# A change to a kernel

A Trainium2 kernel in raw Bass. Each change is traced through the code before it is run; then its result is given, and at the end why.

## The inputs

From the reference program:

~~~python
kernel_name = 'mk_prb_d1_jaxref_r4_9bbe10'
~~~

The reference program's inputs, by name, type and shape:

~~~text
L0_attn_x: float32 [2, 2048, 512]
L0_attn_Wq: float32 [512, 512]
L0_attn_bq: float32 [512]
L0_attn_Wk: float32 [512, 64]
L0_attn_bk: float32 [64]
L0_attn_Wv: float32 [512, 64]
L0_attn_bv: float32 [64]
L0_attn_Wo: float32 [512, 512]
L0_attn_bo: float32 [512]
L0_ffn_gate_w: float32 [512, 8]
L0_ffn_w_gate: float32 [8, 512, 352]
L0_ffn_w_up: float32 [8, 512, 352]
L0_ffn_w_down: float32 [8, 352, 512]
L0_ffn_sw_gate: float32 [512, 704]
L0_ffn_sw_up: float32 [512, 704]
L0_ffn_sw_down: float32 [704, 512]
~~~

## The kernel

This version passes the check below. Parts that the changes do not touch are left out, as marked.

~~~python
from contextlib import ExitStack
import concourse.bass as bass
from concourse import mybir
from concourse.alu_op_type import AluOpType as ALU
ACT = mybir.ActivationFunctionType
AX = mybir.AxisListType
F32 = mybir.dt.float32
F32R = mybir.dt.float32r
BF16 = mybir.dt.bfloat16
I32 = mybir.dt.int32
P = 128
MASKED = -3.0e38
EPS = 1e-5
def layer_kernel(nc, x, Wq, bq, Wk, bk, Wv, bv, Wo, bo, gate_w, w_gate, w_up, w_down,
                 sw_gate, sw_up, sw_down, out):
    B, T, D = x.shape
    E, _, H = w_gate.shape
    HS = sw_gate.shape[1]
    KV = Wk.shape[1]
    DH = 32
    NKV = KV // DH
    TILES = B * T // P
# ... lines 23 to 27 left out
    SLOT_TILES = 2 * B * T // P + E
    HG = P // DH
    GROUPS = D // P
    QB = 512
    NQB = T // QB
# ... lines 33 to 37 left out
    assert HG == 4 and QB == 4 * P and NKV == 2 and GROUPS == 2 * NKV and S_REST == 64
# ... lines 39 to 46 left out
    slot_d = dram("slot_token_scratch", (SLOT_TILES * P, 1), I32)
    ys_d = dram("slot_out_scratch", (SLOT_TILES * P, D))
# ... lines 49 to 51 left out
    def tile(view, t):
        if isinstance(t, int):
            return view[t]
        return view[bass.ds(t, 1)].rearrange("a p d -> (a p) d")
    def wait(eng, sem, value):
        if not isinstance(value, int) or value > 0:
            eng.wait_ge(sem, value)
    def wait_apart(eng, sem, value, passed):
        if not isinstance(value, int) or value > 0:
# ... lines 61 to 63 left out
    with outer:
# ... lines 65 to 76 left out
        expert_of = keep("expert_of", [P, SLOT_TILES], I32)
        with ExitStack() as ctx:
# ... lines 79 to 140 left out
            def has(t):
                if not isinstance(t, int):
# ... lines 143 to 146 left out
            def _(sp):
# ... lines 148 to 157 left out
                def next_x(t):
                    sp.wait_ge(xn_done, t)
                    if not isinstance(t, int) or t < TILES:
# ... lines 161 to 239 left out
            def _(dve):
# ... lines 241 to 282 left out
                def body(t):
# ... lines 284 to 312 left out
                    if before:
                        dve.wait_ge(dn_done, t)
                        dve.wait_ge(xr_ready, t)
                        if not (isinstance(t, int) and t < 2):
# ... lines 317 to 320 left out
            def _(pe):
                def product(dst, lhs, rhs, chunks, k_rows=None):
                    n, last = 0, 3 * chunks - 1
                    for c in range(chunks):
                        rows = P if k_rows is None or c < chunks - 1 else k_rows
                        for a, b in ((0, 0), (0, 1), (1, 0)):
                            ins = pe.matmul(dst, lhs[a][0:rows, c, :], rhs[b](c, rows), start=(n == 0),
                                            stop=(n == last))
# ... lines 329 to 340 left out
                def body(t):
                    before, here, after = has(t)
                    if here:
                        if isinstance(t, int) and t == 0:
# ... lines 345 to 356 left out
                    if here:
                        if isinstance(t, int) and t == 0:
# ... lines 359 to 371 left out
                    if before:
                        if isinstance(t, int) and t == 1:
                            pe.wait_ge(w_lo, 4)
                        pe.wait_ge(hTl_done, t)
                        if not (isinstance(t, int) and t < 2):
# ... lines 377 to 379 left out
        with ExitStack() as ctx:
# ... lines 381 to 388 left out
            tile_start = sb("tile_start", [P, SLOT_TILES])
            score = sb("score", [P, TILES, E])
            tmp = sb("tmp", [P, TILES, E])
            left = sb("left", [P, TILES, E])
# ... lines 393 to 395 left out
            upto = sb("upto", [P, TILES, E])
# ... lines 397 to 400 left out
            owner = sb("owner", [P, E, SLOT_TILES])
            slot_f = sb("slot_f", [P, 2, TILES])
            zero_slots = sb("zero_slots", [P, SLOT_TILES], I32)
# ... lines 404 to 412 left out
            def _(pool):
                pool.iota(rank[:], [[-1, E]], base=E, channel_multiplier=0,
                          allow_small_or_imprecise_dtypes=True).then_inc(made, 1)
                pool.iota(tile_start[:], [[P, SLOT_TILES]], base=0, channel_multiplier=0,
# ... lines 417 to 437 left out
            def _(dve):
# ... lines 439 to 444 left out
                done(dve.tensor_reduce(col[:, 0, :], logits[:], AX.X, ALU.max))
                dve.tensor_tensor(tmp[:], logits[:], over_e(col[:, 0, :]), ALU.subtract).then_inc(score_ready, 1)
                dve.wait_ge(exp_done, 1)
                done(dve.tensor_reduce(col[:, 1, :], score[:], AX.X, ALU.add))
                done(dve.reciprocal(col[:, 2, :], col[:, 1, :]))
                done(dve.tensor_tensor(left[:], score[:], over_e(col[:, 2, :]), ALU.mult))
                dve.wait_ge(made, 7)
                for c in range(2):
                    done(dve.tensor_reduce(weight_of[:, c, :], left[:], AX.X, ALU.max))
                    done(dve.tensor_tensor(tmp[:], left[:], over_e(weight_of[:, c, :]), ALU.is_equal))
                    done(dve.tensor_tensor(tmp[:], tmp[:], rank[:].unsqueeze(1).to_broadcast([P, TILES, E]),
                                           ALU.mult))
                    done(dve.tensor_reduce(col[:, 0, :], tmp[:], AX.X, ALU.max))
                    done(dve.tensor_tensor(chosen[:, c], tmp[:], over_e(col[:, 0, :]), ALU.is_equal))
                    if c == 0:
                        done(dve.scalar_tensor_tensor(out=left[:], in0=chosen[:, 0], scalar=-2.0, in1=left[:],
                                                      op0=ALU.mult, op1=ALU.add))
                dve.tensor_tensor(both[:], chosen[:, 0], chosen[:, 1], ALU.add).then_inc(both_ready, 1)
                dve.wait_ge(counted, 2)
                done(dve.tensor_copy(whole[:], p_whole[:]))
                for e in range(E):
                    done(dve.tensor_tensor_scan(upto[:, :, e], whole[:, :, e], zeros[:], 0.0, ALU.add, ALU.add))
                done(dve.tensor_tensor(within[:], upto[:], whole[:], ALU.subtract))
                done(dve.tensor_tensor(within[:], within[:], p_within[:], ALU.add))
                done(dve.tensor_scalar_add(cnt_i[:, 0, :], upto[:, TILES - 1, :], float(P - 1)))
                done(dve.tensor_scalar(cnt_i[:, 1, :], cnt_i[:, 0, :], P.bit_length() - 1, None,
                                       ALU.logical_shift_right))
                done(dve.tensor_scalar(cnt[:, 0, :], cnt_i[:, 1, :], float(P), None, ALU.mult))
                done(dve.tensor_tensor_scan(cnt[:, 1, :], cnt[:, 0, :], zeros[:, 0:E], 0.0, ALU.add, ALU.add))
                done(dve.tensor_tensor(cnt[:, 2, :], cnt[:, 1, :], cnt[:, 0, :], ALU.subtract))
                done(dve.tensor_tensor(within[:], within[:],
                                       cnt[:, 2, :].unsqueeze(1).to_broadcast([P, TILES, E]), ALU.add))
                for c in range(2):
                    done(dve.tensor_tensor(tmp[:], chosen[:, c], within[:], ALU.mult))
                    done(dve.tensor_reduce(slot_f[:, c, :], tmp[:], AX.X, ALU.add))
                done(dve.tensor_copy(slot_of[:], slot_f[:]))
                done(dve.tensor_scalar(row_i[:, 0], slot_of[:], P.bit_length() - 1, None, ALU.logical_shift_right))
                done(dve.tensor_scalar(slot_f[:], slot_f[:], float(SLOT_TILES), None, ALU.mult))
                dve.scalar_tensor_tensor(out=row_i[:, 1], in0=row_i[:, 0], scalar=float(1 - P * SLOT_TILES),
                                         in1=slot_f[:], op0=ALU.mult, op1=ALU.add)
                done(dve.tensor_scalar(owner[:, 0, :], tile_start[:], cnt[:, 1, 0:1], None, ALU.is_ge))
                for e in range(1, E - 1):
                    done(dve.scalar_tensor_tensor(out=owner[:, e, :], in0=tile_start[:], scalar=cnt[:, 1, e:e + 1],
                                                  in1=owner[:, e - 1, :], op0=ALU.is_ge, op1=ALU.add))
                done(dve.tensor_copy(expert_of[:], owner[:, E - 2, :]))
        with ExitStack() as ctx:
            def sb(name, shape, dt=F32):
                return ctx.enter_context(nc.sbuf_tensor(name, shape, dt))
            def sem(name):
                return ctx.enter_context(nc.semaphore(name))
            UNITS = B * GROUPS
            k_next = sb("k_next", [QROWS, T], F32R)
            k_cur = sb("k_cur", [QROWS, T], F32R)
            v_cur = sb("v_cur", [P, KT, DH])
            ones = sb("ones_v", [P, DH])
            q_raw = sb("q_raw", [P, 2, 4, P])
            q_aug = sb("q_aug", [P, 2, 4, HG, QROWS], F32R)
            q_stack = sb("q_stack", [QROWS, 2, HG, T], F32R)
            chunk_max = sb("chunk_max", [P, 2, 4 * HG * NQB])
            row_max = sb("row_max", [P, 2, 4 * HG])
            probs = sb("probs", [P, 2, HG, QB])
            o_raw = sb("o_raw", [P, 2, QB])
            sum_raw = sb("sum_raw", [P, 2, QB])
            inv_sum = sb("inv_sum", [P, 2, QB])
            o_sb = sb("o_sb", [P, 2, QB])
            p_prep = ctx.enter_context(nc.psum_tensor("p_prep", [P, 2, 512], F32))
            p_sc = ctx.enter_context(nc.psum_tensor("p_sc", [P, HG, QB], F32))
            p_o = ctx.enter_context(nc.psum_tensor("p_o", [P, QB], F32))
            p_sum = ctx.enter_context(nc.psum_tensor("p_sum", [P, QB], F32))
            rows_set, k_loaded, kv_cur = sem("rows_set"), sem("k_loaded"), sem("kv_cur")
            q_loaded = [sem("q_loaded0"), sem("q_loaded1")]
            split_step, q_split = sem("split_step"), sem("q_split")
            prep_made, s_read, t_read = sem("prep_made"), sem("s_read"), sem("t_read")
            fin_step, max_done, aug_read = sem("fin_step"), sem("max_done"), sem("aug_read")
            sc_done, exp_done, pv_done = sem("sc_done"), sem("exp_done2"), sem("pv_done")
            o_out, inv_done, o_ready = sem("o_out"), sem("inv_done"), sem("o_ready")
            scattered, passed = sem("scattered"), sem("passed_a")
            o_stored = [sem("o_stored0"), sem("o_stored1")]
            def preparation():
                by_block = [[("s", qb, h_, qt, c) for h_ in range(HG) for qt in range(4) for c in range(qb + 1)]
# ... lines 525 to 532 stand in the diff
                    NUMBER[a] = len(NUMBER)
            ATOMS = len(NUMBER)
            ORDER = sorted(NUMBER, key=NUMBER.get)
            TURN, N_S, N_T = {}, 0, 0
            for a in ORDER:
                if a[0] == "s":
                    TURN[a], N_S = N_S, N_S + 1
                else:
                    TURN[a], N_T = N_T, N_T + 1
            STEPS = [(qb, kt) for qb in range(NQB) for kt in range(4 * (qb + 1))]
            NS = len(STEPS)
            assert ATOMS % 2 == 0 and NS % 2 == 0
            def q_first(qb, kt):
                return max(kt - 4 * qb, 0) * P
            def spread(work, over):
                cost = [QB - q_first(*STEPS[s]) for s in over]
                total, given, so_far, out_ = sum(cost), 0, 0, {}
                for s, c in zip(over, cost):
                    so_far += c
                    upto_ = -(-len(work) * so_far // total)
# ... lines 553 to 569 stand in the diff
                parts += [[("weigh", 0)], [], [("weigh", 1)]]
                own = any(ahead_by == 0 for ahead_by, _ in mine)
                gaps = 1 if own and more and STEPS[s + 1][1] == 0 else len(parts)
                out_ = []
                for j, part in enumerate(parts):
                    if j < gaps:
                        out_ += [("piece", x) for x in mine[len(mine) * j // gaps:len(mine) * (j + 1) // gaps]]
                    out_ += part
                return out_
            def units(eng, pair):
# ... lines 580 to 586 stand in the diff
            @block.sync
            def _(sp):
                sp.wait_ge(rows_set, 2)
                sp.dma_start(k_next[0:KROWS, :].bitcast(F32), k_d[:, 0, :]).then_inc(k_loaded, 16)
                def load_q(u, qb):
                    slot = qb % 2
                    wait(sp, q_split, 4 * u + qb - 1)
                    src = q_d.rearrange("t p d -> p t d")[:, bass.ds(u // GROUPS * KT + 4 * qb, 4),
                                                          bass.ds(u % GROUPS * P, P)]
                    sp.dma_start(q_raw[:, slot], src).then_inc(q_loaded[slot], 16)
                def store_o(u, qb):
                    sp.wait_ge(o_ready, 4 * u + qb + 1)
                    dst = at_d[bass.ds(u, 1), :, qb * QB:(qb + 1) * QB].rearrange("a p q -> (a p) q")
                    sp.dma_start(dst, o_sb[:, qb % 2]).then_inc(o_stored[qb % 2], 16)
                for qb in range(NQB):
                    load_q(0, qb)
                for qb in range(2):
                    load_q(1, qb)
                def pair(i, work):
                    for half in range(2):
                        u = 2 * i + half
                        if half == 0 and not (isinstance(i, int) and i == UNITS // 2 - 1):
                            sp.wait_ge(kv_cur, 2 * (i + 1))
                            if isinstance(i, int):
# ... lines 611 to 621 stand in the diff
                units(sp, pair)
                for s in o_stored:
                    sp.wait_ge(s, 16 * 2 * UNITS)
            @block.gpsimd
            def _(pool):
                def split(u, qb):
                    slot = qb % 2
                    pool.wait_ge(q_loaded[slot], 16 * (2 * u + qb // 2 + 1))
                    wait(pool, aug_read, 4 * u + qb - 1)
                    pool.sem_inc(passed, 1)
                    raw = q_raw[:, slot].rearrange("p t (h d) -> p t h d", h=HG)
                    pool.tensor_copy(q_aug[:, slot, :, :, 0:DH], raw).then_inc(split_step, 1)
                    pool.tensor_copy(q_aug[:, slot, :, :, 2 * DH:3 * DH], raw).then_inc(split_step, 1)
                    pool.wait_ge(split_step, 2 * (4 * u + qb + 1))
                    pool.tensor_tensor(q_aug[:, slot, :, :, DH:2 * DH], raw, q_aug[:, slot, :, :, 0:DH],
                                       ALU.subtract).then_inc(q_split, 1)
                def weigh_out(u, qb):
                    n, slot = 4 * u + qb, qb % 2
                    pool.wait_ge(inv_done, 4 * (n + 1))
                    wait(pool, o_stored[slot], 16 * (2 * u + qb // 2))
                    pool.tensor_tensor(o_sb[:, slot], o_raw[:, slot], inv_sum[:, slot], ALU.mult).then_inc(o_ready, 1)
                for qb in range(NQB):
                    split(0, qb)
                for c in range(2):
                    for t in range(TILES):
                        pool.indirect_dma_start(slot_d, bass.IndirectOffsetOnAxis(row_i[:, 1, c, t:t + 1], 0),
                                                token[:, t:t + 1], None).then_inc(scattered, 16)
                pool.wait_ge(scattered, 16 * 2 * TILES)
                def beside_unit(u, more):
                    weigh_out(u - 1, 0)
                    split(u, 2)
                    weigh_out(u - 1, 1)
                    split(u, 3)
                    weigh_out(u - 1, 2)
                    if more:
                        split(u + 1, 0)
                        split(u + 1, 1)
                    weigh_out(u - 1, 3)
                split(1, 0)
                split(1, 1)
                with pool.Fori(1, UNITS - 1) as u:
                    beside_unit(u, True)
                beside_unit(UNITS - 1, False)
                for qb in range(NQB):
                    weigh_out(UNITS - 1, qb)
            @block.scalar
            def _(act):
                def take_out(u, qb):
                    slot = qb % 2
                    act.wait_ge(pv_done, NS * u + starts[qb + 1])
                    wait(act, o_ready, 4 * u + qb - 1)
                    act.activation(o_raw[:, slot], p_o[:], ACT.Copy).then_inc(o_out, 1)
                    act.activation(sum_raw[:, slot], p_sum[:], ACT.Copy).then_inc(o_out, 1)
                def weights(u, s, pr):
                    q0 = q_first(*STEPS[s])
                    act.wait_ge(sc_done, 2 * (NS * u + s) + pr + 1)
                    wait(act, pv_done, NS * u + s - 1)
                    act.activation(probs[:, s % 2, 2 * pr:2 * pr + 2, q0:QB], p_sc[:, 2 * pr:2 * pr + 2, q0:QB],
                                   ACT.Exp, scale=SCALE).then_inc(exp_done, 1)
                def stack(u, parity, a):
                    n, qb, h_ = NUMBER[a], a[1], a[2]
                    r0, r1 = (0, KROWS) if a[0] == "t1" else (KROWS, QROWS)
                    act.wait_ge(prep_made, ATOMS * u + n + 1)
                    act.activation(q_stack[r0:r1, parity, h_, qb * QB:(qb + 1) * QB], p_prep[r0:r1, n % 2],
                                   ACT.Copy).then_inc(t_read, 1)
                for a in ahead:
                    if a[0] in ("t1", "t2"):
                        stack(0, 0, a)
                def pair(i, work):
                    act.wait_ge(k_loaded, 16 * (i + 1))
                    wait(act, pv_done, NS * 2 * i)
                    act.activation(k_cur[0:KROWS, :], k_next[0:KROWS, :].bitcast(F32), ACT.Copy).then_inc(kv_cur, 1)
                    for half in range(2):
                        u = 2 * i + half
                        for pr in range(2):
                            weights(u, 0, pr)
                        for s in range(NS):
                            for what, x in layout(s, work[half][s]):
                                if what == "scores" and x % 2 == 1:
                                    weights(u, s + 1, x // 2)
                                elif what == "piece" and x[1][0] in ("t1", "t2"):
                                    stack(u + x[0], (half + x[0]) % 2, x[1])
                            if s + 1 in starts:
                                take_out(u, STEPS[s][0])
                units(act, pair)
            @block.vector
            def _(dve):
                FIN_STEPS = 2
                def atom(u, a):
                    qb = a[1]
                    if a[0] == "fin":
                        base = FIN_STEPS * (4 * u + qb)
                        dve.wait_ge(s_read, N_S * u + TURN[("s", qb, HG - 1, 3, qb)] + 1)
                        n = 4 * HG * (qb + 1)
# ... lines 716 to 718 left out
                        rows = row_max[:, qb % 2].rearrange("p (h t) -> p t h", h=HG).unsqueeze(3)
# ... lines 720 to 724 left out
                    elif a[0] == "s":
# ... lines 726 to 745 left out
                for a in ahead:
                    atom(0, a)
                def pair(i, work):
                    wait(dve, pv_done, NS * 2 * i)
                    dve.tensor_copy(v_cur[:], v_all[:, bass.ds(2 * i // GROUPS * KT, KT),
                                                    bass.ds(i % NKV * DH, DH)]).then_inc(kv_cur, 1)
                    for half in range(2):
                        u = 2 * i + half
                        for s, (qb, kt) in enumerate(STEPS):
                            atoms = work[half][s]
                            if s in starts and not (isinstance(u, int) and u == 0 and s == 0):
                                cut = [len(atoms) * j // 4 for j in range(5)]
                                for j in range(4):
                                    invert(*((u, qb - 1) if s else (u - 1, NQB - 1)), j)
                                    beside_step(u, atoms[cut[j]:cut[j + 1]])
                            else:
                                beside_step(u, atoms)
                units(dve, pair)
                for j in range(4):
                    invert(UNITS - 1, NQB - 1, j)
            @block.tensor
            def _(pe):
                def atom(u, half, ahead_by, a):
                    if a[0] == "fin":
                        return
                    n, qb, slot, par = NUMBER[a], a[1], a[1] % 2, (half + ahead_by) % 2
                    u = u + ahead_by
                    before = ORDER[n - 2]
                    turns, read = (N_S, s_read) if before[0] == "s" else (N_T, t_read)
                    wait(pe, read, turns * (u if n >= 2 else u - 1) + TURN[before] + 1)
                    bank = p_prep[:, n % 2]
                    if a[0] == "s":
                        _, qb, h_, qt, c = a
                        pe.wait_ge(t_read, N_T * u + TURN[("t1", qb, h_)] + 1)
                        keys = keys_of(half, ahead_by) if keys_from is None else keys_from
                        q0 = qb * QB + qt * P
                        lhs = q_stack[0:KROWS, par, h_, q0:q0 + P]
                        if c < qb:
                            ins = pe.matmul(bank[:, 0:512], lhs, keys[0:KROWS, c * 512:(c + 1) * 512], start=True,
                                            stop=True)
                        else:
                            pe.matmul(bank[:, 0:(qt + 1) * P], lhs, keys[0:KROWS, c * 512:c * 512 + (qt + 1) * P],
                                      start=True, stop=False)
                            ins = pe.matmul(bank[:, qt * P:(qt + 1) * P], ident16[:], below16[:], start=False,
                                            stop=True)
                    else:
                        _, qb, h_ = a
                        if a[0] == "t1":
                            pe.wait_ge(q_split, 4 * u + qb + 1)
                            rows = KROWS
                        else:
                            pe.wait_ge(max_done, 4 * u + qb + 1)
                            rows = QROWS
                        for qt in range(4):
                            ins = pe.transpose(bank[0:rows, qt * P:(qt + 1) * P],
                                               q_aug[:, slot, qt, h_, 0:rows].bitcast(F32), ident[:])
                        if a[0] == "t2" and h_ == HG - 1:
                            ins.then_inc(prep_made, 1)
                            pe.wait_ge(prep_made, ATOMS * u + n + 1)
                            pe.sem_inc(aug_read, 1)
                            return
                    ins.then_inc(prep_made, 1)
                def scores(u, half, s, h_):
                    qb, kt = STEPS[s]
                    q0 = q_first(qb, kt)
                    if kt == 0 and h_ == 0:
                        pe.wait_ge(t_read, N_T * u + TURN[("t2", qb, HG - 1)] + 1)
                    if h_ % 2 == 0:
                        wait(pe, exp_done, 2 * (NS * u + s) + h_ // 2 - 1)
                    diagonal = kt >= 4 * qb
                    ins = pe.matmul(p_sc[:, h_, q0:QB], k_cur[:, kt * P:(kt + 1) * P],
                                    q_stack[:, half, h_, qb * QB + q0:(qb + 1) * QB], start=True,
                                    stop=not diagonal)
                    if diagonal:
                        ins = pe.matmul(p_sc[:, h_, q0:q0 + P], ident16[:], above16[:], start=False, stop=True)
                    if h_ % 2 == 1:
                        ins.then_inc(sc_done, 1)
                def weigh(u, s, dst, lhs):
                    qb, kt = STEPS[s]
                    q0 = q_first(qb, kt)
                    if dst is p_o:
                        pe.wait_ge(exp_done, 2 * (NS * u + s) + 2)
                        if kt == 0:
                            wait(pe, o_out, 2 * (4 * u + qb))
                    for h_ in range(HG):
                        ins = pe.matmul(dst[h_ * DH:(h_ + 1) * DH, q0:QB], lhs, probs[:, s % 2, h_, q0:QB],
                                        start=(kt == 0), stop=(s + 1 == starts[qb + 1]))
                    if dst is p_sum:
                        ins.then_inc(pv_done, 1)
                keys_from = k_next
                pe.wait_ge(rows_set, 3)
                pe.wait_ge(k_loaded, 16)
                for a in ahead:
                    atom(0, 0, 0, a)
                keys_from = None
                def pair(i, work):
                    pe.wait_ge(kv_cur, 2 * (i + 1))
                    for half in range(2):
# ... lines 844 to 850 stand in the diff
                                if what == "piece":
                                    atom(u, half, *x)
                                elif what == "scores":
                                    scores(u, half, s + 1, x)
                                elif x == 0:
                                    weigh(u, s, p_o, v_cur[:, STEPS[s][1], :])
                                else:
                                    weigh(u, s, p_sum, ones[:])
                units(pe, pair)
        with ExitStack() as ctx:
            def sb(name, shape, dt=F32):
                return ctx.enter_context(nc.sbuf_tensor(name, shape, dt))
            def pb(name, shape):
                return ctx.enter_context(nc.psum_tensor(name, shape, F32))
            def sem(name):
                return ctx.enter_context(nc.semaphore(name))
            w_gu = sb("w_gu", [P, E, DK, 2, H])
            w_dn = sb("w_dn", [P, E, HC, D])
            gu_h, gu_l = sb("gu_hr", [P, DK, 2, H], F32R), sb("gu_lr", [P, DK, 2, H], F32R)
            dn_h, dn_l = sb("dn_hr", [P, HC, D], F32R), sb("dn_lr", [P, HC, D], F32R)
            slot_token = sb("slot_token", [P, SLOT_TILES], I32)
            index = sb("index", [P, 2], I32)
            xg = sb("xg", [P, 2, D])
            xT_h, xT_l = sb("xT_hr", [P, DK, P], F32R), sb("xT_lr", [P, DK, P], F32R)
            act_g = sb("act_gr", [P, H])
            h = sb("h_r", [P, HC * P])
            hT_h, hT_l = sb("hT_hr", [P, HC, P], F32R), sb("hT_lr", [P, HC, P], F32R)
            ye = sb("ye", [P, D])
            p_x = pb("p_xr", [P, DK, P])
            p_g, p_u = pb("p_gr", [P, 512]), pb("p_ur", [P, 512])
            p_hT = pb("p_hTr", [P, HC, P])
            p_y = pb("p_yr", [P, D])
            w_loaded, slots_loaded, padded = sem("w_loaded_r"), sem("slots_loaded"), sem("padded")
            passed = sem("passed_r")
            passed_act, passed_dve, passed_pool = sem("passed_act"), sem("passed_dve"), sem("passed_pool")
            index_set, gathered = sem("index_set"), [sem("gathered0"), sem("gathered1")]
            gu_hi, gu_lo, gu_used = sem("gu_hi"), sem("gu_lo"), sem("gu_used")
            dn_hi, dn_lo = sem("dn_hi"), sem("dn_lo")
            xT_done, xTh_done, xTl_done = sem("xT_done_r"), sem("xTh_done_r"), sem("xTl_done_r")
            silu_done, h_done = sem("silu_done_r"), sem("h_done_r")
            hT_done, hTh_done, hTl_done = sem("hT_done_r"), sem("hTh_done_r"), sem("hTl_done_r")
            y_done, y_out, y_stored = sem("y_done_r"), sem("y_out_r"), sem("y_stored_r")
            W_DMAS = 4
            def both_slots(eng, body):
                body(0, 0)
                body(1, 1)
                with eng.Fori(1, SLOT_TILES // 2 - 1) as i:
                    body(2 * i, 0)
                    body(2 * i + 1, 1)
                body(SLOT_TILES - 2, 0)
                body(SLOT_TILES - 1, 1)
                body(SLOT_TILES, 0)
            def has(t):
                if not isinstance(t, int):
                    return True, True, True
                return t >= 1, t < SLOT_TILES, t + 1 < SLOT_TILES
            def expert(eng, t, passed_):
                eng.sem_inc(passed_, 1)
                return eng.value_load(expert_of[0:1, bass.ds(t, 1)], min_val=0, max_val=E - 1)
            assert SLOT_TILES % 2 == 0
            block = ctx.enter_context(nc.Block())
            @block.sync
            def _(sp):
                sp.dma_start(slot_token[:], slot_d.rearrange("(p t) o -> p (t o)", p=P)).then_inc(slots_loaded, 16)
                for e in range(E):
                    wait(sp, w_loaded, 16 * W_DMAS * e)
                    sp.dma_start(w_gu[:, e, :, 0, :], w_gate[e].rearrange("(k p) n -> p k n", p=P)
                                 ).then_inc(w_loaded, 16)
                    sp.dma_start(w_gu[:, e, :, 1, :], w_up[e].rearrange("(k p) n -> p k n", p=P)
                                 ).then_inc(w_loaded, 16)
                    sp.dma_start(w_dn[:, e, 0:HC - 1, :], w_down[e, 0:(HC - 1) * P, :].rearrange(
                        "(k p) n -> p k n", p=P)).then_inc(w_loaded, 16)
                    sp.dma_start(w_dn[0:H_REST, e, HC - 1, :], w_down[e, (HC - 1) * P:H, :]).then_inc(w_loaded, 16)
                with sp.Fori(0, SLOT_TILES) as t:
                    sp.wait_ge(y_out, t + 1)
                    sp.dma_start(tile(ys_t, t), ye[:]).then_inc(y_stored, 16)
                sp.wait_ge(y_stored, 16 * SLOT_TILES)
            @block.gpsimd
            def _(pool):
                pool.memset(h[:, H:HC * P], 0.0).then_inc(padded, 1)
                pool.wait_ge(slots_loaded, 16)
                def gather(t, k):
                    if not (isinstance(t, int) and t < 2):
                        pool.wait_ge(gathered[k], 16 * (t // 2))
                        wait_apart(pool, xT_done, t - 1, passed)
                    pool.tensor_copy(index[:, k:k + 1], slot_token[:, bass.ds(t, 1)]).then_inc(index_set, 1)
                    wait_apart(pool, index_set, t + 1, passed)
                    pool.indirect_dma_start(xg[:, k], None, xn_d, bass.IndirectOffsetOnAxis(index[:, k:k + 1], 0)
                                            ).then_inc(gathered[k], 16)
                gather(0, 0)
                gather(1, 1)
# ... lines 942 to 947 stand in the diff
                        pool.wait_ge(dn_hi, HC * t + c + 1)
# ... lines 949 to 956 stand in the diff
                def xT_hi(t):
                    act.wait_ge(xT_done, t + 1)
                    wait(act, gu_used, DK * t)
                    act.activation(xT_h[:], p_x[:], ACT.Copy).then_inc(xTh_done, 1)
                def weights_gu(t):
                    e = expert(act, t, passed_act)
                    act.wait_ge(w_loaded, 16 * W_DMAS * (e + 1))
                    for c in range(DK):
                        wait(act, gu_used, DK * (t - 1) + c + 1)
                        act.activation(gu_h[:, c], w_gu[:, bass.ds(e, 1), c].rearrange("p a b n -> p (a b) n"),
                                       ACT.Copy).then_inc(gu_hi, 1)
                def weights_dn(t):
                    e = expert(act, t, passed_act)
                    wait(act, y_done, t)
                    for c in range(HC):
                        r = P if c < HC - 1 else H_REST
                        act.activation(dn_h[0:r, c, :], w_dn[0:r, bass.ds(e, 1), c, :].rearrange(
                            "p a n -> p (a n)"), ACT.Copy).then_inc(dn_hi, 1)
                xT_hi(0)
                weights_gu(0)
                def body(t, k):
                    before, here, after = has(t)
                    if before:
                        act.wait_ge(hT_done, t)
                        act.activation(hT_h[:], p_hT[:], ACT.Copy).then_inc(hTh_done, 1)
                    if here:
                        act.wait_ge(gu_used, DK * (t + 1))
                        wait(act, h_done, t)
                        act.activation(act_g[:], p_g[:, 0:H], ACT.Silu).then_inc(silu_done, 1)
                    if after:
                        xT_hi(t + 1)
                        weights_gu(t + 1)
                    if before:
                        act.wait_ge(y_done, t)
                        if not (isinstance(t, int) and t < 2):
                            act.wait_ge(y_stored, 16 * (t - 1))
                        act.activation(ye[:], p_y[:], ACT.Copy).then_inc(y_out, 1)
                    if here:
                        weights_dn(t)
                both_slots(act, body)
            @block.vector
            def _(dve):
                dve.wait_ge(padded, 1)
                def xT_lo(t):
                    dve.wait_ge(xTh_done, t + 1)
                    dve.tensor_tensor(xT_l[:], p_x[:], xT_h[:], ALU.subtract).then_inc(xTl_done, 1)
                def weights_gu(t):
                    e = expert(dve, t, passed_dve)
                    for c in range(DK):
                        dve.wait_ge(gu_hi, DK * t + c + 1)
                        dve.tensor_tensor(gu_l[:, c], w_gu[:, bass.ds(e, 1), c].rearrange("p a b n -> p (a b) n"),
                                          gu_h[:, c], ALU.subtract).then_inc(gu_lo, 1)
                xT_lo(0)
                weights_gu(0)
                def body(t, k):
                    before, here, after = has(t)
                    if before:
                        dve.wait_ge(hTh_done, t)
                        dve.tensor_tensor(hT_l[:], p_hT[:], hT_h[:], ALU.subtract).then_inc(hTl_done, 1)
                    if here:
                        dve.wait_ge(silu_done, t + 1)
                        wait(dve, hT_done, t)
                        dve.tensor_tensor(h[:, 0:H], p_u[:, 0:H], act_g[:], ALU.mult).then_inc(h_done, 1)
                    if after:
                        xT_lo(t + 1)
                        weights_gu(t + 1)
                both_slots(dve, body)
            @block.tensor
            def _(pe):
                def transpose_x(t, k):
                    pe.wait_ge(gathered[k], 16 * (t // 2 + 1))
                    wait(pe, xTl_done, t)
                    for c in range(DK):
                        ins = pe.transpose(p_x[:, c, :], xg[:, k, c * P:(c + 1) * P], ident[:])
                    ins.then_inc(xT_done, 1)
                transpose_x(0, 0)
                def body(t, k):
                    before, here, after = has(t)
                    if before:
                        pe.wait_ge(h_done, t)
# ... lines 1037 to 1050 left out
                    if before:
                        pe.wait_ge(hTl_done, t)
                        if not (isinstance(t, int) and t < 2):
# ... lines 1054 to 1062 left out
        with ExitStack() as ctx:
# ... lines 1064 to 1067 left out
            RING = 4
# ... lines 1069 to 1073 left out
            index = sb("index_c", [P, RING, 2], I32)
# ... lines 1075 to 1093 left out
            def beyond(t, n):
                return not (isinstance(t, int) and t < n)
# ... lines 1096 to 1110 left out
            def _(pool):
                def body(t, k):
                    if beyond(t, RING):
                        wait_apart(pool, out_done, t - RING + 1, passed)
                    pool.tensor_copy(index[:, k, :], slot_of[:, :, bass.ds(t, 1)].rearrange("p c a -> p (c a)")
                                     ).then_inc(index_set, 1)
                    wait_apart(pool, index_set, t + 1, passed)
                    for c in range(2):
                        pool.indirect_dma_start(got[:, k, c, :], None, ys_d,
                                                bass.IndirectOffsetOnAxis(index[:, k, c:c + 1], 0)
# ... lines 1121 to 1136 left out
            def _(dve):
# ... lines 1138 to 1143 left out
                def body(t, k):
                    if not (isinstance(t, int) and t + 1 == TILES):
# ... lines 1146 to 1201 left out
~~~

## The check

Each version is built for the chip and then run in the instruction-level simulator with its race detector on. The run must end, and the outputs must be finite and agree with the reference within bounds. A version can fail by a data race, a semaphore race, a deadlock, NaN or inf, wrong values, a read of memory that it has not written, or a refusal by the build. The simulator fills memory that was never written with NaN and refuses most reads of bytes that still belong to an earlier tile.

## Change 1, to the kernel above

~~~diff
--- before.py
+++ after.py
@@ -525,8 +525,20 @@
                             for qb in range(NQB)]
                 first = [[("t1", qb, h_) for h_ in range(HG)] for qb in range(NQB)]
                 last = [[("t2", qb, h_) for h_ in range(HG)] for qb in range(NQB)]
-                return [first[qb] + by_block[qb] + [("fin", qb)] + last[qb] for qb in range(NQB)]
-            PREP = [a for blk in preparation() for a in blk]
+                def between(pieces, among):
+                    out_ = list(among[:2])
+                    for j in range(max(len(pieces), len(among) - 2)):
+                        out_ += pieces[j:j + 1] + among[2 + j:3 + j]
+                    return out_
+                order = first[0]
+                for qb in range(NQB):
+                    work, behind = by_block[qb], last[qb - 1] if qb else []
+                    work = between(behind, work)
+                    ends = len(work) - 2 * HG
+                    later = first[qb + 1] if qb + 1 < NQB else []
+                    order = order + work[:ends] + between(later, work[ends:]) + [("fin", qb)]
+                return order + last[NQB - 1]
+            PREP = preparation()
             NUMBER = {}
             for a in PREP:
                 if a[0] != "fin":
@@ -553,17 +565,20 @@
                     out_[s] = work[given:upto_]
                     given = upto_
                 return out_
-            next_unit = [(1, a) for a in PREP]
-            beside = spread(next_unit, range(NS))
-            blocks = preparation()
-            ahead = blocks[0]
+            next_unit = [(1, a) for a in PREP[:-HG]]
+            left = [(0, a) for a in PREP[-HG:]]
+            upto = [0] + [PREP.index(("t2", qb, HG - 1)) + 1 for qb in range(NQB)]
+            ahead = PREP[:upto[1]]
+            def with_left(work):
+                return {s: left[s:s + 1] + list(work[s]) for s in work}
+            beside = with_left(spread(next_unit, range(NS)))
             starts = [STEPS.index((qb, 0)) for qb in range(NQB)] + [NS]
             beside_first = {}
             for qb in range(NQB):
                 span = range(starts[qb], starts[qb + 1])
-                own = [(0, a) for a in blocks[qb + 1]] if qb + 1 < NQB else next_unit
+                own = [(0, a) for a in PREP[upto[qb + 1]:upto[qb + 2]]] if qb + 1 < NQB else next_unit
                 beside_first.update(spread(own, span))
-            beside_none = {s: [] for s in range(NS)}
+            beside_last = with_left({s: [] for s in range(NS)})
             def layout(s, mine):
                 more = s + 1 < NS
                 parts = [[("scores", 0), ("scores", 1)], [("scores", 2), ("scores", 3)]] if more else []
@@ -580,7 +595,7 @@
                 pair(0, (beside_first, beside))
                 with eng.Fori(1, UNITS // 2 - 1) as i:
                     pair(i, (beside, beside))
-                pair(UNITS // 2 - 1, (beside, beside_none))
+                pair(UNITS // 2 - 1, (beside, beside_last))
             def keys_of(half, ahead_by):
                 return k_next if half == 1 and ahead_by == 1 else k_cur
             block = ctx.enter_context(nc.Block())
@@ -611,11 +626,11 @@
                                 sp.wait_ge(s_read, len([a for a in ahead if a[0] == "s"]))
                             sp.dma_start(k_next[0:KROWS, :].bitcast(F32), k_d[:, bass.ds(i + 1, 1), :].rearrange(
                                 "r a t -> r (a t)")).then_inc(k_loaded, 16)
-                        more = work[half] is not beside_none
+                        more = work[half] is not beside_last
                         for qb in range(NQB):
                             if more and qb < 2:
                                 load_q(u + 1, qb + 2)
-                            elif qb == 2 and more and work[1] is not beside_none:
+                            elif qb == 2 and more and work[1] is not beside_last:
                                 load_q(u + 2, 0)
                                 load_q(u + 2, 1)
                             store_o(u, qb)
@@ -844,7 +859,7 @@
                         u = 2 * i + half
                         for h_ in range(HG):
                             scores(u, half, 0, h_)
-                        if half == 1 and work[1] is not beside_none:
+                        if half == 1 and work[1] is not beside_last:
                             pe.wait_ge(k_loaded, 16 * (i + 2))
                         for s in range(NS):
                             for what, x in layout(s, work[half][s]):
@@ -942,6 +957,8 @@
                 def body(t, k):
                     if isinstance(t, int) and t == SLOT_TILES:
                         return
+                    if not (isinstance(t, int) and t + 2 >= SLOT_TILES):
+                        gather(t + 2, k)
                     e = expert(pool, t, passed_pool)
                     for c in range(HC):
                         r = P if c < HC - 1 else H_REST
@@ -949,8 +966,6 @@
                         pool.tensor_tensor(dn_l[0:r, c, :],
                                            w_dn[0:r, bass.ds(e, 1), c, :].rearrange("p a n -> p (a n)"),
                                            dn_h[0:r, c, :], ALU.subtract).then_inc(dn_lo, 1)
-                    if not (isinstance(t, int) and t + 2 >= SLOT_TILES):
-                        gather(t + 2, k)
                 both_slots(pool, body)
             @block.scalar
             def _(act):
~~~

### Trace

Step 1. Hunks in order.
- `preparation()` now returns one flat list. `t2` atoms of block qb-1 are woven into the `s` atoms of block qb, and `t1` of block qb+1 into its last 8 `s` atoms. `NUMBER`, `ORDER`, `TURN` and the `p_prep` banks (n % 2) follow the new order.
- `next_unit` becomes `PREP[:-HG]`; `left` holds the last four atoms with ahead_by 0; `with_left` puts one of them at the head of each of steps 0..3. `ahead` and the `beside_first` slices use `upto`; `beside_none` becomes `beside_last`.
- `units` passes `beside_last`.
- Sync and tensor replace the identity tests on `beside_none` (two hunks).
- Two pool hunks move `gather(t + 2, k)` ahead of the `dn_l` subtractions.

Step 2. The new list in numbers. The `4 * u + qb` counts give NQB = 4. `by_block` has 16*(qb+1) `s` atoms per block: 16, 32, 48, 64, so 160. With 16 `t1`, 16 `t2` and 4 `fin`, PREP has 196 entries; ATOMS = 192, N_S = 160, N_T = 32. `between` emits the first two of `among`, then alternates, and nothing is dropped: for `between(later, work[ends:])` the eight `s` atoms take four `t1`. With empty `pieces` it returns `among` in order. `return order + last[NQB - 1]` makes the tail `("t2", 3, 0..3)`, numbered 188..191, with TURN 28..31. ATOMS is even, so the assert holds.

Step 3. Does the prologue run? `ahead = PREP[:upto[1]]` ends at `("t2", 0, 3)` and contains `t1` of blocks 0 and 1 plus some block 1 `s` atoms. `t1` of block 1 waits `q_split` 2. Pool `split(0, 1)` has `wait(pool, aug_read, 0)`, which is empty, so it is met. `split(0, 2)` waits `aug_read` 1, given by `("t2", 0, 3)`, the last atom of `ahead`. `t2` of block 0 waits `max_done` 1, and `fin` 0 stands before it. For n = 0 the wait value is 32*(-1)+30+1 = -1, which `wait` skips. The prologue proceeds.

Step 4. Is `q_aug` slot reuse kept? `t1` of block qb+2 comes at the end of block qb+1's work, after `t2` of block qb. `split` of block qb+2 waits `aug_read` 4u+qb+1, which that `t2` raises. The weave therefore keeps reader before writer. The DVE lines of `fin` are partly left out, so their inner accesses cannot be followed.

Step 5. Unit 0, `beside_first`. Spans qb = 0, 1, 2 carry `PREP[upto[qb + 1]:upto[qb + 2]]`; with `upto[4]` = 196 the whole of unit 0's list, its four last `t2` included, is done by step 23. Span qb = 3 (steps 24..39) carries `next_unit`, unit 1's first 192 entries. Its atom n = 0 waits `ORDER[-2]`, which is `("t2", 3, 2)` with TURN 30, so `t_read` >= 32*0+31. All 32 stacks of unit 0 are already issued, so this is met. On pool, `split(1, 2)` needs `aug_read` 5 and follows `weigh_out(0, 0)`; `split(1, 3)` follows `weigh_out(0, 1)`. Those outputs belong to steps up to 11, well before step 24. At the end of unit 0, unit 1 lacks exactly `("t2", 3, 0..3)`: `t_read` reaches 32+28 = 60.

Step 6. Unit 1, half 1, plain `beside`. What stands at step 0? `left[0:1]` gives `(0, ("t2", 3, 0))`. Then comes `spread(next_unit, range(NS))[0]`. Costs: each block's diagonal steps are 512+384+256+128 = 1280, four blocks 5120; the others are 24 steps of 512 = 12288; total 17408. Step 0 has cost 512, so `upto_` = ceil(192*512/17408) = ceil(5.65) = 6. The six are the four `t1` of block 0 and two `s` atoms of unit 2. Hence `("t1", 0, 0)` of unit 2 stands in step 0, while `("t2", 3, 1)`, `("t2", 3, 2)` and `("t2", 3, 3)` of unit 1 stand in steps 1, 2 and 3.

Step 7. Does that order agree with the bank waits? In the tensor `atom`, `before = ORDER[n - 2]`. For unit 2's n = 0 this is index -2, number 190, `("t2", 3, 2)`. The wait is `turns * (u if n >= 2 else u - 1) + TURN[before] + 1` with u already raised to 2: 32*1+30+1 = 63 on `t_read`.

Step 8. Who can bring `t_read` to 63? Its printed increment is in `stack` on ACT, which runs the same piece order. After unit 1's `("t2", 3, 0)` the count is 61. ACT's next stack is unit 2's `t1` n = 0, and it waits `prep_made` >= 192*2+0+1 = 385. PE has made 192+189 = 381 by then, and it cannot issue the n = 0 transposes before its own wait passes. The transposes that would bring `t_read` to 62 and 63 are behind it in PE's program, in steps 1 and 2. PE waits on ACT's read of a transpose that PE itself issues later. No schedule gets past this.

Step 9. Could `layout` move the pieces? It slices `mine` in order into gaps; with a piece of ahead_by 0, `gaps` is 1 only where the next step has kt 0. At s = 0 pieces keep their order, so step 8 is not rescued. Other engines stop too: the next `sc_done` and `pv_done` need PE.

Step 10. The remaining places. Pool's `split(u + 1, 1)` waits `aug_read` 4u+4, given at step 3 of unit u, and `weigh_out(u - 1, 3)` follows it; `take_out(u, 1)` needs that only at the end of step 11, so this adds no cycle of its own. The `beside_last` identity tests match the object passed. The names `left` and `upto` rebind tensors of a stage whose printed uses come earlier. The moved `gather(t + 2, k)` waits for `gathered[k]` and then for `xT_done` of tile t, which needs no `dn_l` of tile t; it belongs to a later stage that is not reached.

Step 11. Weighing. The cycle of steps 6 to 8 is certain on every schedule and is met at the first `beside` half, unit 1 step 0. No race or refusal was found in the printed lines before it. The forecast is a hang: PE waits for `t_read` 63 while it stays at 61.

Verdict before the run: it deadlocks (chance of passing: 4 in 100).

### Result

The version deadlocked.

~~~text
DeadlockException: Deadlock detected!
simulate(): machine quiescent with 16 timeline(s) still parked — deadlock:
  core 0 I-1203: parked on SemWait { wait: SyncWait { sync_type: semaphore, id: 158, ant_name: Some("o_ready"), wait_mode: sem_ge_imm, wait_value: Some(4), wait_reg: None }, receive_overhead_ns: 0 }
  core 0 I-1751: parked on SemWait { wait: SyncWait { sync_type: semaphore, id: 152, ant_name: Some("aug_read"), wait_mode: sem_ge_reg, wait_value: None, wait_reg: Some("Pool_tmp_1735") }, receive_overhead_ns: 8 }
  core 0 I-2193: parked on SemWait { wait: SyncWait { sync_type: semaphore, id: 147, ant_name: Some("prep_made"), wait_mode: sem_ge_imm, wait_value: Some(385), wait_reg: None }, receive_overhead_ns: 8 }
  core 0 I-5265: parked on SemWait { wait: SyncWait { sync_type: semaphore, id: 147, ant_name: Some("prep_made"), wait_mode: sem_ge_imm, wait_value: Some(389), wait_reg: None }, receive_overhead_ns: 7 }
[cut]
~~~

## Trying a fix

Steps 6 to 8 found it. The parked `prep_made` 385 is `stack`'s wait for unit 2's n = 0, so `t_read` stays at 61 of 63. `with_left` must place all of `left` ahead of any `next_unit` piece; step 0 does that and keeps `spread` whole. The message is cut.

~~~diff
--- before.py
+++ after.py
@@ -571,5 +571,5 @@
             ahead = PREP[:upto[1]]
             def with_left(work):
-                return {s: left[s:s + 1] + list(work[s]) for s in work}
+                return {s: (left if s == 0 else []) + list(work[s]) for s in work}
             beside = with_left(spread(next_unit, range(NS)))
             starts = [STEPS.index((qb, 0)) for qb in range(NQB)] + [NS]
~~~

Atoms 188 to 191 now precede the next unit's n = 0 in PE and ACT alike, so every `ORDER[n - 2]` was issued earlier. Step 0 carries ten pieces in five gaps, in equal order on both engines. Pool gets `aug_read` 4u+4 in step 0, before `t1` of block 1 needs its split. The left-out DVE waits and the moved `gather`, not reached before, are the remaining risk; its printed waits need no `dn_l`. Chance of passing: 88 in 100.

The patched version passed the check.

The run confirms that the pieces of `left` at the head of step 0 remove the stall; the patched version was not run on a chip. This cures the fault. It gives up the spread of one leftover per step, also in `beside_last`, where no next unit required that. The forecast names left-out DVE waits as a risk rather than guessing at them. The moved `gather` passed only together with the rest, so no run tested it alone.

## Why change 1 failed

The rule comes from the code: a wait must not depend on an instruction later on its own engine's queue. The wait on `ORDER[n - 2]` and the counts `ATOMS * u + n + 1` both take the atoms to be issued in the order of `NUMBER`, across units as well. Before the change, `next_unit` held the whole of `PREP`, so one unit's list ended before the next one's began. The semaphores form the cycle themselves, so a chip would hang too (not run).

The trace in hindsight. The forecast of a hang was right, and steps 6 to 8 decided it. The `prep_made` count of 381, the 17408 cost total and Pool's `aug_read` 4u+4 also recount correctly. Step 10 saw `split(u + 1, 1)` ahead of `weigh_out(u - 1, 3)`; the parked `o_ready` wait is a consequence of the stall. Step 4 says that the `fin` accesses rest on left-out lines. The passing result shows that the new weave, the moved `gather` and the rebound names, all kept in the patched version, do not together fail this check.

To carry over. When leftover work of one unit is spread beside the next unit's work, compare the issue order with the numbering that the buffer waits use, including the wrap from the first atoms back to the last two of the previous unit.
